# A change to a kernel

A Trainium2 kernel in Tile for eight cores. Each change is traced through the code before it is run; then its result is given, and at the end why.

## The inputs

From the reference program:

~~~python
kernel_name = 'mk_decoder_postln_d1_seqx_r8_0d24fe'
~~~

The reference program's inputs, by name, type and shape, before any split over the cores:

~~~text
x: bfloat16 [16, 100, 128]
ctx_1024: bfloat16 [16, 1444, 128]
L0_attn_Wh: bfloat16 [128, 128]
L0_attn_bh: bfloat16 [128]
L0_attn_Wq: bfloat16 [128, 128]
L0_attn_bq: bfloat16 [128]
L0_attn_Wk: bfloat16 [128, 128]
L0_attn_bk: bfloat16 [128]
L0_attn_Wv: bfloat16 [128, 128]
L0_attn_bv: bfloat16 [128]
L0_attn_beta: bfloat16 [128]
L0_attn_ln_w: bfloat16 [128]
L0_attn_ln_b: bfloat16 [128]
L0_attn_Wo: bfloat16 [128, 128]
L0_attn_bo: bfloat16 [128]
L0_xattn_qln_g: bfloat16 [128]
L0_xattn_qln_b: bfloat16 [128]
L0_xattn_kvln_g: bfloat16 [128]
L0_xattn_kvln_b: bfloat16 [128]
L0_xattn_Wq: bfloat16 [128, 128]
L0_xattn_Wk: bfloat16 [128, 128]
L0_xattn_Wv: bfloat16 [128, 128]
L0_xattn_Wg: bfloat16 [128, 128]
L0_xattn_bg: bfloat16 [128]
L0_xattn_Wo: bfloat16 [128, 128]
L0_ffn_Wr: bfloat16 [128, 8]
L0_ffn_Wg: bfloat16 [8, 128, 512]
L0_ffn_Wu: bfloat16 [8, 128, 512]
L0_ffn_Wd: bfloat16 [8, 512, 128]
~~~

## The kernel

This version passes the check below.

~~~python
import math
import numpy as np
import ml_dtypes
import concourse.tile as tile
from concourse import bass, mybir
N_CORES = 8
NB = 2
NQ = 100
C = 128
NH = 16
KEYS = 1444
NT = 11
REM = KEYS - NT * 128
NE = 8
HID = 512
EPS = 1e-5
HALF = 8 * NQ
DEPTH_SCALE = 1.0 / math.sqrt(12)
F32 = mybir.dt.float32
BF16 = mybir.dt.bfloat16
ALU = mybir.AluOpType
ACT = mybir.ActivationFunctionType
C_ID = 0
C_M144 = 128
C_HM = C_M144 + 144
C_END = C_HM + 4
def _consts():
    a = np.zeros((128, C_END), np.float32)
    a[:, C_ID:C_ID + 128] = np.eye(128)
    j = np.arange(128)
    a[:, C_M144:C_M144 + 128] = (j[:, None] % NH) == (j[None, :] % NH)
    a[:, C_M144 + 128:C_M144 + 144] = (j[:, None] % NH) == np.arange(NH)[None, :]
    for i in range(4):
        a[:, C_HM + i] = ((j % 32) // 8) == i
    return a.astype(ml_dtypes.bfloat16)
def input_shard_spec():
    ax = ("core_a", "core_b", "hbm")
    return {"x": (ax, None, None), "ctx_1024": (ax, None, None)}
def kernel(tc, ins, outs):
    nc = tc.nc
    x, ctx, out = ins["x"], ins["ctx_1024"], outs[0]
    V, S, G, T = nc.vector, nc.scalar, nc.gpsimd, nc.tensor
    consts_d = nc.inline_tensor(_consts())
    from contextlib import ExitStack
    with ExitStack() as es:
        cp = es.enter_context(tc.sbuf_pool(name="cp", bufs=1))
        wk = es.enter_context(tc.sbuf_pool(name="wk", bufs=2))
        pp = es.enter_context(tc.sbuf_pool(name="pp", bufs=4))
        ps = es.enter_context(tc.psum_pool(name="ps", bufs=2))
        def row(name):
            return ins[name][:].unsqueeze(0)
        def col(name):
            return ins[name][:].unsqueeze(1)
        xs = cp.tile([NQ, NB, C], BF16, name="xs")
        nc.sync.dma_start(out=xs[:], in_=x[:, :, :].rearrange("b n c -> n b c"))
        cst = cp.tile([128, C_END], BF16, name="cst")
        S.dma_start(out=cst[:], in_=consts_d[:])
        ident = cst[:, C_ID:C_ID + 128]
        m144 = cst[:, C_M144:C_M144 + 144]
        hmask = cst[:, C_HM:C_HM + 4]
        brow = cp.tile([1, 7, 128], BF16, name="brow")
        BK, BQ, BV, BH, BETA, BO, BG = range(7)
        for i, nm in ((BK, "attn_bk"), (BV, "attn_bv"), (BQ, "attn_bq"), (BH, "attn_bh"), (BETA, "attn_beta")):
            G.dma_start(out=brow[:, i, :], in_=row("L0_" + nm))
        wkvh = cp.tile([128, 3, 128], BF16, name="wkvh")
        wq = cp.tile([128, 128], BF16, name="wq")
        xw = cp.tile([128, 5, 128], BF16, name="xw")
        XQ, XK, XV, XG, XO = range(5)
        cx = cp.tile([128, 23, C], BF16, name="cx")
        wo = cp.tile([128, 128], BF16, name="wo")
        lnw_b = cp.tile([NQ, 128], BF16, name="lnw_b")
        lnb_b = cp.tile([NQ, 128], BF16, name="lnb_b")
        lncol = cp.tile([128, 4], BF16, name="lncol")
        def load_ctx(b, t0, n, eng):
            s0 = 12 * b + t0
            eng.dma_start(out=cx[:, s0:s0 + n, :],
                          in_=ctx[b, 128 * t0:128 * (t0 + n), :].rearrange("(p t) d -> p t d", t=n))
        V.memset(cx[:, 11, :], 0.0)
        nc.sync.dma_start(out=wkvh[:, 0, :], in_=ins["L0_attn_Wk"][:, :])
        nc.sync.dma_start(out=wq[:], in_=ins["L0_attn_Wq"][:, :])
        nc.sync.dma_start(out=wkvh[:, 1, :], in_=ins["L0_attn_Wv"][:, :])
        load_ctx(0, 0, 4, nc.sync)
        nc.sync.dma_start(out=wkvh[:, 2, :], in_=ins["L0_attn_Wh"][:, :])
        nc.sync.dma_start(out=xw[:, XK, :], in_=ins["L0_xattn_Wk"][:, :])
        nc.sync.dma_start(out=xw[:, XQ, :], in_=ins["L0_xattn_Wq"][:, :])
        nc.sync.dma_start(out=lnw_b[:], in_=ins["L0_attn_ln_w"][:].partition_broadcast(NQ))
        nc.sync.dma_start(out=lnb_b[:], in_=ins["L0_attn_ln_b"][:].partition_broadcast(NQ))
        nc.sync.dma_start(out=xw[:, XV, :], in_=ins["L0_xattn_Wv"][:, :])
        for i, nm in enumerate(["kvln_g", "kvln_b", "qln_g", "qln_b"]):
            G.dma_start(out=lncol[:, i:i + 1], in_=col("L0_xattn_" + nm))
        G.dma_start(out=brow[:, BO, :], in_=row("L0_attn_bo"))
        G.dma_start(out=brow[:, BG, :], in_=row("L0_xattn_bg"))
        nc.sync.dma_start(out=wo[:], in_=ins["L0_attn_Wo"][:, :])
        load_ctx(0, 4, 7, nc.sync)
        nc.sync.dma_start(out=xw[:, XG, :], in_=ins["L0_xattn_Wg"][:, :])
        nc.sync.dma_start(out=xw[:, XO, :], in_=ins["L0_xattn_Wo"][:, :])
        nc.sync.dma_start(out=cx[0:REM, 11, :], in_=ctx[0, 128 * NT:KEYS, :])
        nc.sync.dma_start(out=cx[64:64 + REM, 11, :], in_=ctx[1, 128 * NT:KEYS, :])
        load_ctx(1, 0, 11, nc.sync)
        wr = cp.tile([128, NE], BF16, name="wr")
        nc.sync.dma_start(out=wr[:], in_=ins["L0_ffn_Wr"][:, :])
        wg = cp.tile([128, NE, HID], BF16, name="wg")
        wu = cp.tile([128, NE, HID], BF16, name="wu")
        wd = cp.tile([128, NE, HID], BF16, name="wd")
        for h in range(2):
            e = slice(4 * h, 4 * h + 4)
            nc.sync.dma_start(out=wg[:, e, :], in_=ins["L0_ffn_Wg"][e].rearrange("e c h -> c e h"))
            nc.sync.dma_start(out=wu[:, e, :], in_=ins["L0_ffn_Wu"][e].rearrange("e c h -> c e h"))
            nc.sync.dma_start(out=wd[:, e, :].rearrange("p e (t c) -> p e t c", t=4),
                              in_=ins["L0_ffn_Wd"][e].rearrange("e (p t) c -> p e t c", t=4))
        ones = cp.tile([1, 2 * NQ], BF16, name="ones")
        V.memset(ones[:], 1.0)
        vo = cp.tile([NQ, NB, 144], BF16, name="vo")
        V.memset(vo[:, :, 128:144], 1.0)
        tw = cp.tile([1, 4], F32, name="tw")
        S.activation(tw[:, 0:1], ones[:, 0:1], ACT.Sigmoid)
        vext = cp.tile([128, 24, NH, 9], BF16, name="vext")
        V.memset(vext[:, 0:11, :, 8], 1.0)
        V.memset(vext[:, 12:23, :, 8], 1.0)
        for s_, k0 in ((11, 0), (23, 64)):
            G.memset(vext[:, s_, :, :], 0.0)
            G.memset(vext[k0:k0 + REM, s_, :, 8], 1.0)
        xhT = cp.tile([128, 23, 128], BF16, name="xhT")
        neghalf = cp.tile([128, 4], F32, name="neghalf")
        V.memset(neghalf[:], -0.5)
        epsc = cp.tile([128, 2], F32, name="epsc")
        V.memset(epsc[:, 0:1], EPS)
        V.memset(epsc[:, 1:2], EPS * EPS / (1.0 + EPS))
        Pb = [cp.tile([128, HALF + 28], BF16, name="P%d" % i) for i in range(4)]
        for i in range(4):
            G.memset(Pb[i][:, HALF:HALF + 28], 0.0)
        def psm(nm="mm", shape=(128, 512), dt=F32):
            return ps.tile(list(shape), dt, name=nm, tag="mm", bufs=2)
        def psp(nm="pp", shape=(128, 512), dt=F32):
            return ps.tile(list(shape), dt, name=nm, tag="pp", bufs=1)
        def pss():
            return ps.tile([128, 2, 512], F32, name="ss", tag="ss")
        def bn(src, nm):
            st = wk.tile([NQ, 6], F32, name="st" + nm)
            mv = wk.tile([NQ, 2], F32, name="mv" + nm)
            V.bn_stats(st[:], src)
            V.bn_aggr(mv[:], st[:])
            return mv
        def rsqrt(dst, var, eps):
            p, n = var.shape[0], var.shape[1]
            ve = wk.tile([128, 4], F32, name="ve")
            G.tensor_scalar_add(ve[0:p, 0:n], var, eps)
            G.tensor_tensor(out=dst, in0=ve[0:p, 0:n], in1=neghalf[0:p, 0:n], op=ALU.pow)
        xT = cp.tile([128, NB, NQ], BF16, name="xT")
        ks = cp.tile([NQ, NB, 128], BF16, name="ks")
        qT = cp.tile([128, NB, NQ], BF16, name="qT")
        hw = cp.tile([NQ, NB, 128], F32, name="hw")
        hb = cp.tile([NQ, NB, 128], F32, name="hb")
        hmf = cp.tile([128, 4], F32, name="hmf")
        wkm = cp.tile([128, 4, 128], BF16, name="wkm")
        A = cp.tile([128, 4, 512], BF16, name="A")
        wT = cp.tile([128, 3, 128], BF16, name="wT")
        lnf = cp.tile([128, 4], F32, name="lnf")
        Us = [[cp.tile([128, 400], BF16, name="U%d%d" % (b, g)) for g in range(4)] for b in range(NB)]
        x1s = [cp.tile([NQ, 128], F32, name="x1_%d" % b) for b in range(NB)]
        gates = [cp.tile([NQ, 128], F32, name="gate%d" % b) for b in range(NB)]
        x2s = [cp.tile([NQ, 128], F32, name="x2_%d" % b) for b in range(NB)]
        x2bs = [cp.tile([NQ, 128], BF16, name="x2b_%d" % b) for b in range(NB)]
        x2Ts = [cp.tile([128, NQ], BF16, name="x2T_%d" % b) for b in range(NB)]
        xcs = [cp.tile([128, NE, NQ], BF16, name="xc_%d" % b) for b in range(NB)]
        D = {}
        def phase_a(b):
            xb = xs[:, b, :]
            p2 = psm()
            T.matmul(p2[:, 0:144], lhsT=ks[:, b, :], rhs=vo[:, b, :], start=True, stop=True)
            M = wk.tile([128, 144], BF16, name="M")
            V.tensor_mul(M[:], p2[:, 0:144], m144)
            yield "kv"
            p3 = psm()
            T.matmul(p3[0:NQ, 0:144], lhsT=qT[:, b, :], rhs=M[:], start=True, stop=True)
            yield "num"
            r = wk.tile([NQ, 16], F32, name="rden")
            V.reciprocal(r[:], p3[0:NQ, 128:144])
            at = wk.tile([NQ, 128], F32, name="at")
            V.tensor_mul(at[:].rearrange("p (m h) -> p m h", h=NH),
                         p3[0:NQ, 0:128].rearrange("p (m h) -> p m h", h=NH),
                         r[:].unsqueeze(1).to_broadcast([NQ, 8, NH]))
            mv = bn(at[:], "a")
            rs = wk.tile([NQ, 1], F32, name="rsa")
            rsqrt(rs[:], mv[:, 1:2], EPS)
            yield "stat"
            V.scalar_tensor_tensor(at[:], in0=at[:], scalar=mv[:, 0:1], in1=hw[:, b, :],
                                   op0=ALU.subtract, op1=ALU.mult)
            yield "stt"
            if b:
                yield
            gt = wk.tile([NQ, 128], BF16, name="gt")
            V.scalar_tensor_tensor(gt[:], in0=at[:], scalar=rs[:], in1=hb[:, b, :], op0=ALU.mult, op1=ALU.add)
            yield "gt"
            if b:
                yield
            p4 = psm()
            T.matmul(p4[0:NQ, 0:128], lhsT=ones[:, 0:NQ], rhs=brow[:, BO, :], start=True, stop=False)
            pg = psm("gTp", (128, NQ), BF16)
            T.transpose(pg[:], gt[:], ident[0:NQ, 0:NQ])
            yield "T"
            gT = wk.tile([128, NQ], BF16, name="gT")
            V.tensor_copy(gT[:], pg[:])
            yield "gT"
            if b:
                yield
            T.matmul(p4[0:NQ, 0:128], lhsT=gT[:], rhs=wo[:], start=False, stop=True)
            yield "wo"
            y = wk.tile([NQ, 128], F32, name="ya")
            V.scalar_tensor_tensor(y[:], in0=p4[0:NQ, 0:128], scalar=0.0, in1=xb, op0=ALU.max, op1=ALU.add)
            mv = bn(y[:], "b")
            r2 = wk.tile([NQ, 2], F32, name="r2")
            rsqrt(r2[:, 0:1], mv[:, 1:2], EPS * EPS / (1.0 + EPS))
            rsqrt(r2[:, 1:2], mv[:, 1:2], EPS)
            yield "stat2"
            if b:
                yield
                yield
            z = wk.tile([NQ, 128], BF16, name="z")
            V.tensor_scalar(z[:], y[:], mv[:, 0:1], r2[:, 0:1], op0=ALU.subtract, op1=ALU.mult)
            yield "z"
            if b:
                yield
            pz = psm("zTp", (128, NQ), BF16)
            T.transpose(pz[:], z[:], ident[0:NQ, 0:NQ])
            yield "zT"
            qn = wk.tile([128, NQ], BF16, name="qn")
            V.tensor_scalar(qn[:], pz[:], lnf[:, 2:3], lnf[:, 3:4], op0=ALU.mult, op1=ALU.add)
            D["a", b] = (y, mv, r2, qn)
            yield "qn"
        def make_u(b):
            qn = D["a", b][3]
            ups = []
            for g in range(4):
                up = psm()[:] if g < 2 or b else u2[:, g % 2, :]
                for i in range(4):
                    T.matmul(up[:, NQ * i:NQ * i + NQ], lhsT=A[:, g, 128 * i:128 * i + 128], rhs=qn[:],
                             start=True, stop=True)
                if b == 0 and g % 2 == 0:
                    u2 = pss()
                    S.copy(out=Us[b][g][:], in_=up[:, 0:400])
                else:
                    V.tensor_copy(Us[b][g][:], up[:, 0:400])
                yield
        def phase_b(b):
            y, mv, r2, qn = D["a", b]
            V.tensor_scalar(x1s[b][:], y[:], mv[:, 0:1], r2[:, 1:2], op0=ALU.subtract, op1=ALU.mult)
            p6 = psm()
            T.matmul(p6[0:NQ, 0:128], lhsT=ones[:, 0:NQ], rhs=brow[:, BG, :], start=True, stop=False)
            T.matmul(p6[0:NQ, 0:128], lhsT=qn[:], rhs=wT[:, 1, :], start=False, stop=True)
            yield
            yield
            S.activation(gates[b][:], p6[0:NQ, 0:128], ACT.Tanh, scale=0.5)
            G.tensor_scalar(gates[b][:], gates[b][:], 1.0, 0.5, op0=ALU.add, op1=ALU.mult)
            yield
        groups = {0: (0, 2), 6: (2, 2), 1: (4, 4), 2: (8, 4), 3: (12, 4), 4: (16, 4), 5: (20, 3)}
        def pbn(gi, t):
            t0, n = groups[gi]
            if t == 0:
                D["p", gi] = (wk.tile([128, 4, 6], F32, name="cst6"), wk.tile([128, 4, 2], F32, name="cmv", bufs=3),
                              wk.tile([128, 4], F32, name="crs", bufs=3))
            if t < n:
                V.bn_stats(D["p", gi][0][:, t, :], cx[:, t0 + t, :])
        def paggr(gi):
            t0, n = groups[gi]
            st, mv, rs = D["p", gi]
            for t in range(n):
                V.bn_aggr(mv[:, t, :], st[:, t, :])
            rsqrt(rs[:, 0:n], mv[:, 0:n, 1], EPS)
        def pnorm(gi, ts, eng):
            t0, n = groups[gi]
            st, mv, rs = D["p", gi]
            if ("xh", gi) not in D:
                D["xh", gi] = wk.tile([128, 4, 128], BF16, name="xh")
            xh = D["xh", gi]
            for t in ts:
                if t < n:
                    eng.tensor_scalar(xh[:, t, :], cx[:, t0 + t, :], mv[:, t, 0:1], rs[:, t:t + 1],
                                      op0=ALU.subtract, op1=ALU.mult)
        def ptrans(gi):
            t0, n = groups[gi]
            pt = psp("xhTp", (128, 4, 128), BF16)
            for t in range(n):
                T.transpose(pt[:, t, :], D["xh", gi][:, t, :], ident)
                if t == n - 1:
                    V.tensor_scalar(xhT[:, t0:t0 + n, :], pt[:, 0:n, :], lnf[:, 0:1], lnf[:, 1:2],
                                    op0=ALU.mult, op1=ALU.add)
                    if gi == 2:
                        V.memset(xhT[:, 11, REM:64], 0.0)
                        V.memset(xhT[:, 11, 64 + REM:128], 0.0)
                yield
        def vproj(gi):
            t0, n = groups[gi]
            pv = psp()
            for t in range(n):
                T.matmul(pv[:, 128 * t:128 * t + 128], lhsT=xhT[:, t0 + t, :], rhs=wT[:, 0, :], start=True, stop=True)
                if t < n - 1:
                    yield
            m = 3 if gi == 2 else n
            V.tensor_copy(vext[:, t0:t0 + m, :, 0:8],
                          pv[:, 0:128 * m].rearrange("p (t h e) -> p t h e", h=NH, e=8))
            if gi == 2:
                for s_, k0 in ((11, 0), (23, 64)):
                    V.tensor_copy(vext[k0:k0 + REM, s_, :, 0:8],
                                  pv[k0:k0 + REM, 384:512].rearrange("p (h e) -> p h e", e=8))
            yield
        SC = 1.0 / math.sqrt(8.0)
        def score(k, slot, half, parts):
            P = Pb[k % 4]
            sp = pss()
            for g2 in range(2):
                for (b, k0, kn) in parts:
                    T.matmul(sp[k0:k0 + kn, g2, 0:400], lhsT=xhT[:, slot, k0:k0 + kn],
                             rhs=Us[b][2 * half + g2][:], start=True, stop=True, tile_position=(0, k0))
            S.activation(P[:, 0:HALF].rearrange("p (g c) -> p g c", g=2), sp[:, :, 0:400], ACT.Exp, scale=SC)
        def apply(k, slot, half, parts):
            P = Pb[k % 4]
            for (b, k0, kn) in parts:
                vs = 23 if k0 else slot
                for h in range(8):
                    hh = 8 * half + h
                    T.matmul(acc[:, b, 9 * hh:9 * hh + 9], lhsT=P[:, NQ * h:NQ * h + 128],
                             rhs=vext[:, vs, hh, :], start=(k == 0 and h == 0),
                             stop=(slot == (11 if b == 0 else 22)), skip_group_check=True)
        def layernorm(y, dsts):
            mv = bn(y, "c")
            rs = wk.tile([NQ, 1], F32, name="rsc")
            rsqrt(rs[:], mv[:, 1:2], EPS)
            yield 2
            for d in dsts:
                V.tensor_scalar(d, y, mv[:, 0:1], rs[:], op0=ALU.subtract, op1=ALU.mult)
        def post_attn(b):
            t9 = acc[0:NQ, b, :].rearrange("q (h e) -> q h e", e=9)
            r = wk.tile([NQ, NH], F32, name="rx")
            V.reciprocal(r[:], t9[:, :, 8])
            yg = wk.tile([NQ, NH, 8], F32, name="yg")
            V.tensor_mul(yg[:], t9[:, :, 0:8], r[:].unsqueeze(2).to_broadcast([NQ, NH, 8]))
            yb = wk.tile([NQ, 128], BF16, name="yb")
            V.tensor_mul(yb[:], yg[:].rearrange("q h e -> q (h e)"), gates[b][:])
            yield 1
            py = psm("yTp", (128, NQ), BF16)
            T.transpose(py[:], yb[:], ident[0:NQ, 0:NQ])
            yield 0
            yT = wk.tile([128, NQ], BF16, name="yT")
            V.tensor_copy(yT[:], py[:])
            yield 1
            po = psm()
            T.matmul(po[0:NQ, 0:128], lhsT=yT[:], rhs=wT[:, 2, :], start=True, stop=True)
            yield 0
            y = wk.tile([NQ, 128], F32, name="yx")
            V.tensor_add(y[:], po[0:NQ, 0:128], x1s[b][:])
            yield from layernorm(y[:], [x2bs[b][:], x2s[b][:]])
            yield 1
        def route(b):
            px = psm("x2Tp", (128, NQ), BF16)
            T.transpose(px[:], x2bs[b][:], ident[0:NQ, 0:NQ])
            yield 0
            V.tensor_copy(x2Ts[b][:], px[:])
            yield 1
            pr = psm()
            T.matmul(pr[0:NQ, 0:NE], lhsT=x2Ts[b][:], rhs=wr[:], start=True, stop=True)
            yield 0
            mx = wk.tile([NQ, 8], F32, name="mx")
            V.max(mx[:], pr[0:NQ, 0:NE])
            nm = wk.tile([NQ, 1], F32, name="nmx")
            V.tensor_scalar(nm[:], mx[:, 0:1], mx[:, 1:2], -0.5, op0=ALU.add, op1=ALU.mult)
            mk = wk.tile([NQ, NE], F32, name="mk")
            V.tensor_scalar(mk[:], pr[0:NQ, 0:NE], mx[:, 1:2], 0.5 * DEPTH_SCALE, op0=ALU.is_ge, op1=ALU.mult)
            yield 1
            th = wk.tile([NQ, NE], F32, name="th")
            S.activation(th[:], pr[0:NQ, 0:NE], ACT.Tanh, bias=nm[:])
            yield 1
            cw = wk.tile([NQ, NE], BF16, name="cw")
            V.scalar_tensor_tensor(cw[:], in0=th[:], scalar=1.0, in1=mk[:], op0=ALU.add, op1=ALU.mult)
            dg = wk.tile([NQ, NE, NQ], BF16, name="dg")
            for k in range(2):
                V.tensor_mul(dg[:, 4 * k:4 * k + 4, :], ident[0:NQ, 0:NQ].unsqueeze(1).to_broadcast([NQ, 4, NQ]),
                             cw[:, 4 * k:4 * k + 4].unsqueeze(2).to_broadcast([NQ, 4, NQ]))
                yield 1
                pc = psm()
                T.matmul(pc[:, 0:400], lhsT=x2bs[b][:], rhs=dg[:, 4 * k:4 * k + 4, :].rearrange("q e n -> q (e n)"),
                         start=True, stop=True)
                yield 0
                dst = xcs[b][:, 4 * k:4 * k + 4, :].rearrange("c e n -> c (e n)")
                if b == 1:
                    S.copy(out=dst, in_=pc[:, 0:400])
                else:
                    V.tensor_copy(dst, pc[:, 0:400])
                yield 1
        def lagged(g):
            for lag in g:
                for _ in range((lag or 0) + 1):
                    yield
        mine = [cp.tile([NQ, C], BF16, name="mine%d" % b) for b in range(NB)]
        class Ffn:
            def __init__(self, b, po):
                self.b, self.po, self.ps, self.h = b, po, {}, {}
            def g(self, e, slot=None):
                if slot is None:
                    t = pss()
                    slot = (t[:, 0, :], t[:, 1, :])
                self.ps[e] = slot
                for t in range(4):
                    T.matmul(slot[0][:, NQ * t:NQ * t + NQ], lhsT=wg[:, e, t::4], rhs=x2Ts[self.b][:],
                             start=True, stop=True)
            def u(self, e):
                for t in range(4):
                    T.matmul(self.ps[e][1][:, NQ * t:NQ * t + NQ], lhsT=wu[:, e, t::4], rhs=xcs[self.b][:, e, :],
                             start=True, stop=True)
            def gu(self, e, slot=None):
                self.g(e, slot)
                self.u(e)
            def silu(self, e):
                self.s = wk.tile([128, 400], BF16, name="sg", bufs=4)
                S.activation(self.s[:], self.ps[e][0][:, 0:400], ACT.Silu)
                self.h[e] = self.s
            def mul(self, e):
                hh = wk.tile([128, 400], BF16, name="hh", bufs=4)
                V.tensor_mul(hh[:], self.h[e][:], self.ps[e][1][:, 0:400])
                self.h[e] = hh
            def mul_pool(self, e):
                ub = wk.tile([128, 400], BF16, name="ub", bufs=3)
                S.copy(out=ub[:], in_=self.ps[e][1][:, 0:400])
                hh = wk.tile([128, 400], BF16, name="hh", bufs=4)
                G.tensor_mul(hh[:], self.h[e][:], ub[:])
                self.h[e] = hh
            def down(self, e):
                for t in range(4):
                    T.matmul(self.po[0:NQ, 0:128], lhsT=self.h[e][:, NQ * t:NQ * t + NQ],
                             rhs=wd[:, e, 128 * t:128 * t + 128],
                             start=(e == 0 and t == 0), stop=(e == NE - 1 and t == 3))
            def finish(self):
                y = wk.tile([NQ, 128], F32, name="yf")
                V.tensor_add(y[:], self.po[0:NQ, 0:128], x2s[self.b][:])
                yield from layernorm(y[:], [mine[self.b][:]])
        def weights_a():
            for i in range(4):
                S.mul(wkm[:, i, :], xw[:, XK, :], hmf[:, i:i + 1])
        def weights_b():
            for gp in range(2):
                pa = pss()
                for g2 in range(2):
                    g = 2 * gp + g2
                    T.matmul(pa[:, g2, :], lhsT=xw[32 * g:32 * g + 32, XQ, :],
                             rhs=wkm[32 * g:32 * g + 32, :, :].rearrange("p i d -> p (i d)"),
                             start=True, stop=True, tile_position=(32 * g, 0))
                S.copy(out=A[:, 2 * gp:2 * gp + 2, :], in_=pa[:])
        def weights_c(ks_):
            pt = psm("wTp", (128, 3, 128), BF16)
            for k in ks_:
                T.transpose(pt[:, k, :], xw[:, (XV, XG, XO)[k], :], ident)
            S.copy(out=wT[:, ks_[0]:ks_[-1] + 1, :], in_=pt[:, ks_[0]:ks_[-1] + 1, :])
        def pull(g, n=1):
            for _ in range(n):
                if next(g, "end") == "end":
                    return
        def chain(*gs):
            for g in gs:
                yield from g
        man = es.enter_context(tc.manual_schedule())
        V.tensor_copy(hmf[:], hmask)
        ptx = psm("xTp", (128, NB, NQ), BF16)
        for b in range(NB):
            T.transpose(ptx[:, b, :], xs[:, b, :], ident[0:NQ, 0:NQ])
        V.tensor_copy(xT[:], ptx[:])
        pkv = [pss() for b in range(NB)]
        def proj(b, i, wi, rows):
            o = pkv[b][0:NQ, 0 if i < 2 else 1, 128 * (i % 2):128 * (i % 2) + 128]
            T.matmul(o, lhsT=xT[:, b, :], rhs=wkvh[:, wi, :], start=True, stop=False)
            for j, rr in enumerate(rows):
                T.matmul(o, lhsT=ones[:, 0:NQ], rhs=brow[:, rr, :], start=False, stop=(j == len(rows) - 1))
            return o
        ko = proj(0, 0, 0, [BK])
        S.activation(ks[:, 0, :], ko, ACT.Sigmoid)
        vp = psm("vp")
        T.matmul(vp[0:NQ, 0:128], lhsT=xT[:, 0, :], rhs=wkvh[:, 1, :], start=True, stop=False)
        T.matmul(vp[0:NQ, 0:128], lhsT=ones[:, 0:NQ], rhs=brow[:, BV, :], start=False, stop=True)
        V.tensor_copy(vo[:, 0, 0:128], vp[0:NQ, 0:128])
        pq = psm("pq")
        T.matmul(pq[:, 0:200], lhsT=wq[:], rhs=xT[:].rearrange("c b q -> c (b q)"), start=True, stop=False)
        T.matmul(pq[:, 0:200], lhsT=brow[:, BQ, :], rhs=ones[:], start=False, stop=True)
        S.activation(qT[:].rearrange("c b q -> c (b q)"), pq[:, 0:200], ACT.Sigmoid)
        a0 = phase_a(0)
        pull(a0)
        k1 = proj(1, 0, 0, [BK])
        S.activation(ks[:, 1, :], k1, ACT.Sigmoid)
        S.activation(tw[:, 1:2], epsc[0:1, 0:1], ACT.Exp)
        weights_a()
        pbn(0, 0)
        pbn(0, 1)
        pull(a0)
        h0 = proj(0, 3, 2, [BH, BETA])
        pull(a0)
        V.tensor_mul(hw[:, 0, :], h0, lnw_b[:])
        pull(a0)
        V.tensor_mul(hb[:, 0, :], h0, lnb_b[:])
        paggr(0)
        pull(a0)
        pull(a0)
        pbn(6, 0)
        pull(a0)
        pull(a0)
        pbn(6, 1)
        weights_b()
        S.copy(out=lnf[:], in_=lncol[:])
        S.mul(lnf[:, 2:3], lnf[:, 2:3], (1.0 + EPS) ** -0.5)
        vh = psp("vh")
        for (c0, wi, rows) in ((0, 1, [BV]), (128, 2, [BH, BETA])):
            o = vh[0:NQ, c0:c0 + 128]
            T.matmul(o, lhsT=xT[:, 1, :], rhs=wkvh[:, wi, :], start=True, stop=False)
            for rr in rows:
                T.matmul(o, lhsT=ones[:, 0:NQ], rhs=brow[:, rr, :], start=False, stop=(rr == rows[-1]))
        weights_c([0])
        pull(a0)
        pnorm(0, [0, 1], V)
        V.tensor_copy(vo[:, 1, 0:128], vh[0:NQ, 0:128])
        pull(a0)
        V.tensor_mul(hw[:, 1, :], vh[0:NQ, 128:256], lnw_b[:])
        pull(a0)
        V.tensor_mul(hb[:, 1, :], vh[0:NQ, 128:256], lnb_b[:])
        paggr(6)
        pull(a0)
        for _ in ptrans(0):
            pass
        pbn(1, 0)
        pbn(1, 1)
        a1 = phase_a(1)
        pull(a1)
        mu0 = make_u(0)
        pull(mu0)
        pull(mu0)
        pbn(1, 2)
        pull(mu0, 9)
        pbn(1, 3)
        paggr(1)
        pnorm(6, [0, 1], V)
        pull(a1)
        acc = ps.tile([128, 2, 144], F32, name="acc", tag="acc", bufs=1)
        steps = []
        for t in range(NT):
            for half in range(2):
                steps.append((t, half, [(0, 0, 128)]))
        for half in range(2):
            steps.append((11, half, [(0, 0, 64), (1, 64, 64)]))
        for t in range(NT):
            for half in range(2):
                steps.append((12 + t, half, [(1, 0, 128)]))
        fill = {}
        def at(k, g, n=100):
            for i in range(k, k + n):
                fill.setdefault(i, []).append(g)
        def call(f, *args):
            f(*args)
            yield
        def twice(g):
            while next(g, "end") != "end":
                next(g, "end")
                yield
        at(0, twice(ptrans(6)), 1)
        at(1, twice(vproj(0)), 1)
        at(2, twice(vproj(6)), 1)
        at(1, chain(a1, make_u(1)))
        at(21, call(weights_c, [1, 2]))
        at(23, phase_b(0))
        at(30, phase_b(1))
        for g in range(1, 6):
            j = 8 * g
            if g > 1:
                k0 = max(j - 18, 0)
                at(k0, chain(call(pbn, g, 0), call(pbn, g, 1), call(pbn, g, 2), call(pbn, g, 3), call(paggr, g)))
            k0 = j - 12 if g > 2 else j - 10 if g > 1 else 0
            at(k0, call(pnorm, g, [0], G), 1)
            at(k0, call(pnorm, g, [1], V), 1)
            at(k0 + 1, call(pnorm, g, [2], V), 1)
            at(k0 + 2, call(pnorm, g, [3], V), 1)
            at(j - 7 if g > 1 else 4, twice(ptrans(g)), 2)
            at(j - 3 if g > 1 else 7, twice(vproj(g)), 2)
        at(26, lagged(chain(post_attn(0), route(0))))
        for k, st in enumerate(steps):
            score(k, *st)
            if k >= 2:
                apply(k - 2, *steps[k - 2])
            for g in fill.get(k, []):
                pull(g)
        for k in (44, 45):
            apply(k, *steps[k])
        for k in range(46, 90):
            for g in fill.get(k, []):
                pull(g)
        every = [cp.tile([NQ, N_CORES, C], BF16, name="every%d" % b) for b in range(NB)]
        with tc.collective(replica_groups=[list(range(8))], shared_outs=[e[:] for e in every], sems=2) as cc:
            def send(b):
                cc.remote_dma_broadcast_einops(every[b][:], mine[b][:], remote_sem=cc.sems[b],
                                               repeat="R p f -> S p R f")
            def store(b):
                cc.wait_inc(cc.sems[b], 16, acquire=[every[b][:]])
                o = out[b::2, :, :].rearrange("r n c -> n r c")
                nc.sync.dma_start(out=o[0:96], in_=every[b][0:96])
                S.dma_start(out=o[96:NQ], in_=every[b][96:NQ])
            S.activation(tw[:, 3:4], epsc[0:1, 0:1], ACT.Silu)
            f0 = Ffn(0, psp("facc0"))
            c1 = chain(post_attn(1), route(1))
            def c(n=1):
                pull(c1, n)
            f0.gu(0)
            f0.gu(1)
            c()
            f0.silu(0)
            c(2)
            f0.silu(1)
            c(2)
            f0.mul(0)
            f0.mul(1)
            f0.gu(2)
            f0.down(0)
            f0.gu(3)
            f0.down(1)
            c()
            f0.silu(2)
            f0.mul_pool(2)
            c(2)
            c()
            f0.silu(3)
            c()
            f0.gu(4)
            c()
            f0.mul_pool(3)
            f0.down(2)
            f0.gu(5)
            c()
            f0.silu(4)
            c(2)
            f0.mul_pool(4)
            c()
            f0.silu(5)
            f0.down(3)
            f0.gu(6)
            c(3)
            f0.mul_pool(5)
            f0.silu(6)
            f0.mul(6)
            f0.down(4)
            f0.gu(7)
            f0.silu(7)
            f0.mul(7)
            f1 = Ffn(1, ps.tile([128, 512], F32, name="facc1", tag="acc", bufs=1))
            f1.gu(0)
            f0.down(5)
            f0.down(6)
            f1.gu(1)
            f0.down(7)
            fin = f0.finish()
            f1.gu(2, (psm()[:], psm()[:]))
            for e in range(NE):
                f1.silu(e)
                f1.mul(e)
                if e == 1:
                    pull(fin)
                if e == 3:
                    pull(fin)
                    send(0)
                f1.down(e)
                if e + 3 < NE:
                    f1.gu(e + 3, (psm()[:], psm()[:]) if e % 3 == 2 else None)
                if e == 6:
                    store(0)
            for _ in f1.finish():
                pass
            send(1)
            store(1)
~~~

## The check

Each version is built for the chip and then run in the instruction-level simulator with its race detector on. The run must end, and the outputs must be finite and agree with the reference within bounds. A version can fail by a data race, a semaphore race, a deadlock, NaN or inf, wrong values, a read of memory that it has not written, or a refusal by the build. The simulator fills memory that was never written with NaN and refuses most reads of bytes that still belong to an earlier tile. Tile gives a tile its slot at its first write; tiles of one tag take their slots in the order in which the code first writes them, while other ready work may be reordered; a deadlock over slots is found when the kernel is built.

## Change 1, to the kernel above

~~~diff
--- before.py
+++ after.py
@@ -77,20 +77,20 @@
                           in_=ctx[b, 128 * t0:128 * (t0 + n), :].rearrange("(p t) d -> p t d", t=n))
         V.memset(cx[:, 11, :], 0.0)
         nc.sync.dma_start(out=wkvh[:, 0, :], in_=ins["L0_attn_Wk"][:, :])
+        nc.sync.dma_start(out=wkvh[:, 1, :], in_=ins["L0_attn_Wv"][:, :])
         nc.sync.dma_start(out=wq[:], in_=ins["L0_attn_Wq"][:, :])
-        nc.sync.dma_start(out=wkvh[:, 1, :], in_=ins["L0_attn_Wv"][:, :])
         load_ctx(0, 0, 4, nc.sync)
         nc.sync.dma_start(out=wkvh[:, 2, :], in_=ins["L0_attn_Wh"][:, :])
-        nc.sync.dma_start(out=xw[:, XK, :], in_=ins["L0_xattn_Wk"][:, :])
-        nc.sync.dma_start(out=xw[:, XQ, :], in_=ins["L0_xattn_Wq"][:, :])
         nc.sync.dma_start(out=lnw_b[:], in_=ins["L0_attn_ln_w"][:].partition_broadcast(NQ))
         nc.sync.dma_start(out=lnb_b[:], in_=ins["L0_attn_ln_b"][:].partition_broadcast(NQ))
+        nc.sync.dma_start(out=xw[:, XK, :], in_=ins["L0_xattn_Wk"][:, :])
+        nc.sync.dma_start(out=wo[:], in_=ins["L0_attn_Wo"][:, :])
+        nc.sync.dma_start(out=xw[:, XQ, :], in_=ins["L0_xattn_Wq"][:, :])
         nc.sync.dma_start(out=xw[:, XV, :], in_=ins["L0_xattn_Wv"][:, :])
+        G.dma_start(out=brow[:, BO, :], in_=row("L0_attn_bo"))
         for i, nm in enumerate(["kvln_g", "kvln_b", "qln_g", "qln_b"]):
             G.dma_start(out=lncol[:, i:i + 1], in_=col("L0_xattn_" + nm))
-        G.dma_start(out=brow[:, BO, :], in_=row("L0_attn_bo"))
         G.dma_start(out=brow[:, BG, :], in_=row("L0_xattn_bg"))
-        nc.sync.dma_start(out=wo[:], in_=ins["L0_attn_Wo"][:, :])
         load_ctx(0, 4, 7, nc.sync)
         nc.sync.dma_start(out=xw[:, XG, :], in_=ins["L0_xattn_Wg"][:, :])
         nc.sync.dma_start(out=xw[:, XO, :], in_=ins["L0_xattn_Wo"][:, :])
@@ -208,6 +208,8 @@
             yield "wo"
             y = wk.tile([NQ, 128], F32, name="ya")
             V.scalar_tensor_tensor(y[:], in0=p4[0:NQ, 0:128], scalar=0.0, in1=xb, op0=ALU.max, op1=ALU.add)
+            yield from phase_a2(b, y)
+        def phase_a2(b, y):
             mv = bn(y[:], "b")
             r2 = wk.tile([NQ, 2], F32, name="r2")
             rsqrt(r2[:, 0:1], mv[:, 1:2], EPS * EPS / (1.0 + EPS))
@@ -458,83 +460,109 @@
             for g in gs:
                 yield from g
         man = es.enter_context(tc.manual_schedule())
-        V.tensor_copy(hmf[:], hmask)
+        jk = ps.tile([128, 512], F32, name="junk", tag="acc", bufs=1)
+        def warm(n):
+            for _ in range(n):
+                T.matmul(jk[:, 0:128], lhsT=cst[:, 0:128], rhs=cst[:, 0:128], start=True, stop=True)
         ptx = psm("xTp", (128, NB, NQ), BF16)
         for b in range(NB):
             T.transpose(ptx[:, b, :], xs[:, b, :], ident[0:NQ, 0:NQ])
         V.tensor_copy(xT[:], ptx[:])
+        V.tensor_copy(hmf[:], hmask)
         pkv = [pss() for b in range(NB)]
-        def proj(b, i, wi, rows):
-            o = pkv[b][0:NQ, 0 if i < 2 else 1, 128 * (i % 2):128 * (i % 2) + 128]
-            T.matmul(o, lhsT=xT[:, b, :], rhs=wkvh[:, wi, :], start=True, stop=False)
+        def proj(o, b, wi, rows):
             for j, rr in enumerate(rows):
-                T.matmul(o, lhsT=ones[:, 0:NQ], rhs=brow[:, rr, :], start=False, stop=(j == len(rows) - 1))
+                T.matmul(o, lhsT=ones[:, 0:NQ], rhs=brow[:, rr, :], start=(j == 0), stop=False)
+            T.matmul(o, lhsT=xT[:, b, :], rhs=wkvh[:, wi, :], start=False, stop=True)
             return o
-        ko = proj(0, 0, 0, [BK])
+        ko = proj(pkv[0][0:NQ, 0, 0:128], 0, 0, [BK])
         S.activation(ks[:, 0, :], ko, ACT.Sigmoid)
         vp = psm("vp")
-        T.matmul(vp[0:NQ, 0:128], lhsT=xT[:, 0, :], rhs=wkvh[:, 1, :], start=True, stop=False)
-        T.matmul(vp[0:NQ, 0:128], lhsT=ones[:, 0:NQ], rhs=brow[:, BV, :], start=False, stop=True)
+        proj(vp[0:NQ, 0:128], 0, 1, [BV])
         V.tensor_copy(vo[:, 0, 0:128], vp[0:NQ, 0:128])
-        pq = psm("pq")
-        T.matmul(pq[:, 0:200], lhsT=wq[:], rhs=xT[:].rearrange("c b q -> c (b q)"), start=True, stop=False)
-        T.matmul(pq[:, 0:200], lhsT=brow[:, BQ, :], rhs=ones[:], start=False, stop=True)
+        pq = psp("pq")
+        T.matmul(pq[:, 0:200], lhsT=brow[:, BQ, :], rhs=ones[:], start=True, stop=False)
+        T.matmul(pq[:, 0:200], lhsT=wq[:], rhs=xT[:].rearrange("c b q -> c (b q)"), start=False, stop=True)
         S.activation(qT[:].rearrange("c b q -> c (b q)"), pq[:, 0:200], ACT.Sigmoid)
-        a0 = phase_a(0)
+        pbn(0, 0)
+        p2 = psm()
+        T.matmul(p2[:, 0:144], lhsT=ks[:, 0, :], rhs=vo[:, 0, :], start=True, stop=True)
+        M = wk.tile([128, 144], BF16, name="M")
+        V.tensor_mul(M[:], p2[:, 0:144], m144)
+        h0 = proj(pkv[1][0:NQ, 0, 0:128], 0, 2, [BH, BETA])
+        hb0 = wk.tile([NQ, 128], BF16, name="hb0", bufs=1)
+        V.tensor_mul(hb0[:], h0, lnb_b[:])
+        p3 = psm()
+        T.matmul(p3[0:NQ, 0:144], lhsT=qT[:, 0, :], rhs=M[:], start=True, stop=True)
+        r = wk.tile([NQ, 16], F32, name="rden")
+        V.reciprocal(r[:], p3[0:NQ, 128:144])
+        aa = wk.tile([NQ, 128], F32, name="at")
+        V.tensor_mul(aa[:].rearrange("p (m h) -> p m h", h=NH),
+                     p3[0:NQ, 0:128].rearrange("p (m h) -> p m h", h=NH),
+                     r[:].unsqueeze(1).to_broadcast([NQ, 8, NH]))
+        V.tensor_mul(hw[:, 0, :], h0, lnw_b[:])
+        mva = bn(aa[:], "a")
+        k1 = proj(pkv[0][0:NQ, 0, 0:128], 1, 0, [BK])
+        ph = psm("hbTp", (128, NQ), BF16)
+        T.transpose(ph[:], hb0[:], ident[0:NQ, 0:NQ])
+        hbT = wk.tile([128, NQ], BF16, name="hbT", bufs=1)
+        S.copy(out=hbT[:], in_=ph[:])
+        S.activation(ks[:, 1, :], k1, ACT.Sigmoid)
+        rs = wk.tile([NQ, 1], F32, name="rsa")
+        rsqrt(rs[:], mva[:, 1:2], EPS)
+        at_ = wk.tile([NQ, 128], BF16, name="atb", bufs=1)
+        V.scalar_tensor_tensor(at_[:], in0=aa[:], scalar=mva[:, 0:1], in1=hw[:, 0, :],
+                               op0=ALU.subtract, op1=ALU.mult)
+        pP2 = psp("pP2")
+        T.matmul(pP2[0:NQ, 0:128], lhsT=ones[:, 0:NQ], rhs=brow[:, BO, :], start=True, stop=False)
+        T.matmul(pP2[0:NQ, 0:128], lhsT=hbT[:], rhs=wo[:], start=False, stop=True)
+        P2 = wk.tile([NQ, 128], F32, name="P2", bufs=1)
+        S.copy(out=P2[:], in_=pP2[0:NQ, 0:128])
+        weights_a()
+        pg = psm("gTp", (128, NQ), BF16)
+        T.transpose(pg[:], at_[:], ident[0:NQ, 0:NQ])
+        gT = wk.tile([128, NQ], BF16, name="gT")
+        V.tensor_copy(gT[:], pg[:])
+        p4 = psm()
+        T.matmul(p4[0:NQ, 0:128], lhsT=gT[:], rhs=wo[:], start=True, stop=True)
+        pbn(0, 1)
+        paggr(0)
+        ya = wk.tile([NQ, 128], F32, name="ya")
+        V.scalar_tensor_tensor(ya[:], in0=p4[0:NQ, 0:128], scalar=rs[:], in1=P2[:], op0=ALU.mult, op1=ALU.add)
+        V.scalar_tensor_tensor(ya[:], in0=ya[:], scalar=0.0, in1=xs[:, 0, :], op0=ALU.max, op1=ALU.add)
+        a0 = phase_a2(0, ya)
+        vh = psp("vh")
+        weights_b()
+        S.activation(tw[:, 1:2], epsc[0:1, 0:1], ACT.Exp)
         pull(a0)
-        k1 = proj(1, 0, 0, [BK])
-        S.activation(ks[:, 1, :], k1, ACT.Sigmoid)
-        S.activation(tw[:, 1:2], epsc[0:1, 0:1], ACT.Exp)
-        weights_a()
-        pbn(0, 0)
-        pbn(0, 1)
-        pull(a0)
-        h0 = proj(0, 3, 2, [BH, BETA])
-        pull(a0)
-        V.tensor_mul(hw[:, 0, :], h0, lnw_b[:])
-        pull(a0)
-        V.tensor_mul(hb[:, 0, :], h0, lnb_b[:])
-        paggr(0)
+        for (c0, wi, rows) in ((0, 1, [BV]), (128, 2, [BH, BETA])):
+            proj(vh[0:NQ, c0:c0 + 128], 1, wi, rows)
+        V.tensor_copy(vo[:, 1, 0:128], vh[0:NQ, 0:128])
+        V.tensor_mul(hw[:, 1, :], vh[0:NQ, 128:256], lnw_b[:])
+        V.tensor_mul(hb[:, 1, :], vh[0:NQ, 128:256], lnb_b[:])
+        S.copy(out=lnf[:], in_=lncol[:])
+        S.mul(lnf[:, 2:3], lnf[:, 2:3], (1.0 + EPS) ** -0.5)
+        weights_c([0])
+        warm(4)
         pull(a0)
         pull(a0)
-        pbn(6, 0)
+        warm(3)
         pull(a0)
-        pull(a0)
-        pbn(6, 1)
-        weights_b()
-        S.copy(out=lnf[:], in_=lncol[:])
-        S.mul(lnf[:, 2:3], lnf[:, 2:3], (1.0 + EPS) ** -0.5)
-        vh = psp("vh")
-        for (c0, wi, rows) in ((0, 1, [BV]), (128, 2, [BH, BETA])):
-            o = vh[0:NQ, c0:c0 + 128]
-            T.matmul(o, lhsT=xT[:, 1, :], rhs=wkvh[:, wi, :], start=True, stop=False)
-            for rr in rows:
-                T.matmul(o, lhsT=ones[:, 0:NQ], rhs=brow[:, rr, :], start=False, stop=(rr == rows[-1]))
-        weights_c([0])
-        pull(a0)
+        mu0 = make_u(0)
         pnorm(0, [0, 1], V)
-        V.tensor_copy(vo[:, 1, 0:128], vh[0:NQ, 0:128])
-        pull(a0)
-        V.tensor_mul(hw[:, 1, :], vh[0:NQ, 128:256], lnw_b[:])
-        pull(a0)
-        V.tensor_mul(hb[:, 1, :], vh[0:NQ, 128:256], lnb_b[:])
-        paggr(6)
-        pull(a0)
+        pull(mu0)
+        pull(mu0)
         for _ in ptrans(0):
             pass
-        pbn(1, 0)
-        pbn(1, 1)
+        pull(mu0, 9)
+        pbn(6, 0)
+        pbn(6, 1)
+        paggr(6)
+        pnorm(6, [0, 1], V)
+        for t in range(4):
+            pbn(1, t)
+        paggr(1)
         a1 = phase_a(1)
-        pull(a1)
-        mu0 = make_u(0)
-        pull(mu0)
-        pull(mu0)
-        pbn(1, 2)
-        pull(mu0, 9)
-        pbn(1, 3)
-        paggr(1)
-        pnorm(6, [0, 1], V)
-        pull(a1)
         acc = ps.tile([128, 2, 144], F32, name="acc", tag="acc", bufs=1)
         steps = []
         for t in range(NT):
~~~

### Trace

1. The diff, hunk by hunk.
 - Loads: the DMAs into `wkvh[:, 1, :]`, `wq`, `xw[:, XK/XQ, :]`, `wo`, `lnw_b`, `lnb_b`, `brow[:, BO, :]` change places in the queues; no shapes change.
 - `phase_a`: its tail from `mv = bn(y[:], "b")` onward becomes `phase_a2(b, y)`.
 - Prologue: new `jk` tile in PSUM tag "acc"; `proj` takes its output and puts the bias matmuls first; `vp` uses `proj`; `pq` moves from tag "mm" to "pp".
 - Batch 0 attention is written inline with new wk tiles `hb0`, `hbT`, `atb`, `P2` and PSUM tiles `ph`, `pP2`. `hb[:, 0, :]` is no longer made.
 - Ordering: `vh`, `weights_b`, `weights_c([0])`, `make_u(0)`, `pbn/paggr/pnorm` are reordered. Neither early `pull(a1)` remains.

2. Loads. Are all destinations still filled before being read? Each line keeps its source and destination, and all sit before the compute code; Tile orders readers after the writing DMA's semaphore. Nothing is dropped: `BO` and `wo` occur once each. Closed.

3. `proj` flags. For `[BH, BETA]`: j=0 has `start=True`, j=1 has False, then the `xT` matmul has `start=False, stop=True`. For `[BK]`: one start, then accumulate. The sum is the same. `pq` has the bias with `start=True`, shape [128,200] from `brow[:, BQ, :]` (K=1) and `ones` (1×200), then `wq`. In `vh` the second group's start clears the bank's bits while the first group is finished; by the Trainium skill's PSUM page only bits are cleared, not data, so columns 0:128 survive for `vo[:, 1, 0:128]`.

4. Algebra. Old: gt = at·rs + hb, then y = max(gt·Wo + bo, 0) + x. New: `p4` = at_·Wo, `P2` = bo + hb0·Wo, `ya` = p4·rs + P2, then max with 0, plus `xs[:, 0, :]`. `rs` is [NQ,1], one value per query, and `p4` rows are queries, so the scale commutes with the product. `hbT` is the transpose of `hb0`, [128,100], used as lhsT against `wo`: correct orientation. `aa` minus `mva[:, 0:1]` times `hw[:, 0, :]` matches; `hw[:, 0, :]` is written two lines before its first use. Rounding to bf16 happens in the same number of places roughly: `at_`, `hb0`. Does anyone still read `hb[:, 0, :]`? Only `phase_a(b)` does, and `phase_a(0)` is no longer made. Closed.

5. Operands. Each V instruction has at most one PSUM tensor: `hb0` takes h0 and SBUF `lnb_b`; `ya` takes p4 and SBUF `P2`; `M` takes p2 and SBUF `m144`. ScalarE reads `ph` in bf16, and reading any dtype from PSUM is allowed. `ph` has 100 columns, an even unit-step run. G touches only SBUF.

6. Tag "mm", two slots. Sequence: ptx, vp, p2, p3, ph, pg, p4, wTp, zTp, up0, up1. p2 needs ptx's copy to `xT`: earlier. p3 needs vp's copy: earlier. ph needs `M`: earlier. pg needs `reciprocal` and `aa`: earlier. p4 needs the S copy of `ph`: earlier. wTp needs `gT`: earlier. zTp needs the `ya` read: earlier. up0 needs wTp's S copy, up1 needs `qn`. No wait points forward.

7. Tag "pp", one slot: pq read by the `qT` activation before pP2; pP2 read by the `P2` copy before vh's first write; vh read three times by V before `ptrans(0)`. Tag "ss", two slots: pkv[0] carries ko, then k1 in the same columns. May k1 overwrite ko before the sigmoid reads it? Both go through one tile, so the write-after-read is tracked. pkv[1] holds h0, read by `hb0` and `hw`. `weights_b` then needs both freed, and all those readers stand above it. No cycle.

8. `phase_a2(0, ya)` pulls: first runs stat2, second z, third zT, fourth qn and sets `D["a", 0]`. Four pulls are written, one before `warm(4)`, two after, one after `warm(3)`; `mu0` starts only then. `make_u(0)` needs `A`, made by `weights_b`, and later `lnf` precedes the qn step. `ptrans(0)` needs `lnf` and `pnorm(0)`; both earlier.

9. The junk tile. `jk` is [128,512] fp32, one bank, tag "acc", bufs=1; PSUM stays at 2+1+4+1 = 8 banks. The seven matmuls write finite identity data and none is read. Its last use precedes `apply(0)` at k=2, so `acc` can take the slot. Could the set bits in columns 0:127 make `acc` accumulate on junk? `apply` gives `start=(k == 0 and h == 0)`; that first matmul has M=128, four quadrants, and per the Trainium skill's PSUM page a `first_mm` clears the bits of the whole bank in those quadrants. h=1 at columns 9:18 then overwrites, and b=1 columns 144:288 too. Closed.

10. Lost `a1` pulls. `at(1, chain(a1, make_u(1)))` gives one pull per k from k=1. Yields of `phase_a(1)`: kv, num, stat, stt, blank, gt, blank, T, gT, blank, wo, stat2, blank, blank, z, blank, zT, qn: 18. Formerly two came before the loop, so U finished at k=20; now `Us[1][0..3]` are written at k=19, 20, 21, 22. Is that late? The first reader is `steps[22]` = (11, half 0), with `Us[1][0]` and `Us[1][1]`, done at 19 and 20. `steps[23]` reads `Us[1][2]` and `Us[1][3]`, done at 21 and at k=22's fill, which precedes `score(23)`. It just holds.

11. Shifted fills on "mm". At k=21 make_u's g=2 tile is copied by V before `weights_c([1, 2])` in the list; at k=22 g=3 is consumed within its pull. `phase_b(0)` starts at 23, holding p6 to 25; `post_attn(0)` at 26. p4 of batch 1 is held from k=8 to 12 with only pg beside it. `phase_b(1)` at 30 finds `D["a", 1]` set at k=18.

12. Group statistics. cst6 order 0, 6, 1 on two slots: `paggr(0)` precedes group 1. xh: `ptrans(0)` frees before `pnorm(1)`. `pnorm(6)` precedes the fill `ptrans(6)` at k=0, which fills slots 2 and 3 before `score(4)`. New wk tiles add about 1.2 KiB. The wk name "P2" repeats a cp name, but the pools differ and repeated names occur inside one pool already, so tags do not merge.

13. Weighing: no fault found. The riskiest access is `score(23)` reading `Us[1][3]`, closed by the k=22 pull coming before it; next is `acc` after `jk`, closed by the `start` of k=0, h=0. The forecast is that the version passes.

Verdict before the run: it passes the check (chance of passing: 88 in 100).

### Result

The version passed the check.

## Why change 1 passed

A near version deadlocked:

~~~text
concourse.bass_interp.DeadlockException: Deadlock detected!
Tile xhTp_367 (needed by I-368, InstMatmult from kernel.py::286) is waiting for a slot of tag 'pp' of pool 'ps' (bufs=1); all of that tag's slots are held by vh_301.
If the tiles on a line above must be live at the same time, raise bufs= for their tag or give some of them another tag.
Core 0, ins I-369, InstMatmult from kernel.py::286 deadlocked waiting for instruction I-368, InstMatmult from kernel.py::286 to start in instruction I-369
Core 0, ins I-370, InstTensorScalarPtr from kernel.py::288 deadlocked waiting for instruction I-368, InstMatmult from kernel.py::286 to complete in instruction I-370
[cut]
~~~

From that version to this one:

~~~diff
--- before.py
+++ after.py
@@ -536,8 +536,9 @@
         S.activation(tw[:, 1:2], epsc[0:1, 0:1], ACT.Exp)
         pull(a0)
-        pbn(6, 0)
-        pbn(6, 1)
         for (c0, wi, rows) in ((0, 1, [BV]), (128, 2, [BH, BETA])):
             proj(vh[0:NQ, c0:c0 + 128], 1, wi, rows)
+        V.tensor_copy(vo[:, 1, 0:128], vh[0:NQ, 0:128])
+        V.tensor_mul(hw[:, 1, :], vh[0:NQ, 128:256], lnw_b[:])
+        V.tensor_mul(hb[:, 1, :], vh[0:NQ, 128:256], lnb_b[:])
         S.copy(out=lnf[:], in_=lncol[:])
         S.mul(lnf[:, 2:3], lnf[:, 2:3], (1.0 + EPS) ** -0.5)
@@ -547,5 +548,4 @@
         pull(a0)
         warm(3)
-        V.tensor_copy(vo[:, 1, 0:128], vh[0:NQ, 0:128])
         pull(a0)
         mu0 = make_u(0)
@@ -556,6 +556,6 @@
             pass
         pull(mu0, 9)
-        V.tensor_mul(hw[:, 1, :], vh[0:NQ, 128:256], lnw_b[:])
-        V.tensor_mul(hb[:, 1, :], vh[0:NQ, 128:256], lnb_b[:])
+        pbn(6, 0)
+        pbn(6, 1)
         paggr(6)
         pnorm(6, [0, 1], V)
~~~

The fragile place is the one-slot tag 'pp' in the reordered prologue. `pq`, `pP2`, `vh` and the `xhTp` tile of `ptrans(0)` take that slot in turn, and a later tile gets it only when every reader of the earlier one has run. `ptrans(0)` allocates `psp("xhTp", ...)`, so all reads of `vh` must stand before it.

In this version they do. `V.tensor_copy(vo[:, 1, 0:128], vh[0:NQ, 0:128])` and the two multiplies into `hw[:, 1, :]` and `hb[:, 1, :]` follow directly on the `proj` calls that fill `vh`, well ahead of `for _ in ptrans(0)`.

The near version kept the `hw` and `hb` multiplies after `ptrans(0)` and `pull(mu0, 9)`. VectorE runs in written order under `manual_schedule`, and `ptrans(0)` ends in a VectorE `tensor_scalar` that reads the transposes. So the transposes waited for the slot held by `vh`, and the multiplies that would release `vh` stood behind that `tensor_scalar`. The message says this: `xhTp_367` waits for tag 'pp', held by `vh_301`, and I-370 waits on I-368. The rule (one slot, released after its last reader) comes from the code's `bufs=1` and the message.

On a chip. No chip run of this version is shown, and a pass in the simulator leaves that open.

The trace in hindsight. Step 7 decided it: "vh read three times by V before `ptrans(0)`", the order the near version lacked. Step 4 is false in "`hw[:, 0, :]` is written two lines before its first use": the `scalar_tensor_tensor` that reads it stands eleven lines below the write. The order that the step relies on still holds, so nothing turns on the count. The result settles the doubts over `Us[1][3]` at k=22 before `score(23)`, and over `acc` after `jk`.

To carry over. When a prologue under a manual schedule is reordered, check for each one-slot PSUM tag that every reader of the old tile is written before the first write of the next tile, above all where both tiles are read by the same in-order engine.
